# A change to a kernel

A Trainium2 kernel in raw Bass. Each change is traced through the code before it is run; then its result is given, and at the end why.

## The inputs

The reference program's inputs, by name, type and shape:

~~~text
L0_attn_a_x: float32 [4, 512, 128]
L0_attn_a_W: float32 [400, 128]
L0_attn_b_Wi: float32 [128, 128]
L0_attn_b_Wf: float32 [128, 128]
L0_attn_b_Wg: float32 [128, 128]
L0_attn_b_conv_i: float32 [128, 4]
L0_attn_b_conv_f: float32 [128, 4]
L0_attn_b_g_norm_weight: float32 [128]
L0_attn_b_Wo: float32 [128, 128]
L0_ffn_gate_w: float32 [8, 128]
L0_ffn_expert_bias: float32 [8]
L0_ffn_w1: float32 [8, 128, 352]
L0_ffn_w2: float32 [8, 352, 128]
L0_ffn_w3: float32 [8, 128, 352]
~~~

## The kernel

This version passes the check below. Parts that the changes do not touch are left out, as marked.

~~~python
from contextlib import ExitStack
import concourse.bass as bass
from concourse import mybir
F32 = mybir.dt.float32
BF16 = mybir.dt.bfloat16
I32 = mybir.dt.int32
U32 = mybir.dt.uint32
ALU = mybir.AluOpType
ACT = mybir.ActivationFunctionType
AX = mybir.AxisListType
ADD, SUB, MUL = ALU.add, ALU.subtract, ALU.mult
P = 128
B, T, C = 4, 512, 128
NT = B * T // P
TB = T // P
# ... lines 16 to 20 left out
NE, HID = 8, 352
# ... lines 22 to 24 left out
HT = NT // 2
# ... lines 26 to 52 left out
def build(nc, x, W, Wi, Wf, Wg, conv_i, conv_f, gnw, Wo, gate_w, ebias, w1, w2, w3, out):
# ... lines 54 to 59 left out
    with ExitStack() as ctx:
# ... lines 61 to 64 left out
        ps = ctx.enter_context(nc.psum_tensor("ps", [P, 8, 512], F32))
# ... lines 66 to 72 left out
        iom8 = sb("iom8", [P, NE])
        iojob = sb("iojob", [P, JOBS])
        io128 = sb("io128", [P, HT])
        carry1 = sb("carry1", [P, NE, HT])
# ... lines 77 to 82 left out
        ebt = sb("ebt", [P, NE])
        WT = sb("WT", [P, 3 * C + H])
        gwT = sb("gwT", [P, NE])
# ... lines 86 to 88 left out
        xT = sb("xT", [P, NT * P])
# ... lines 90 to 107 left out
        s_xT = sem("s_xT")
# ... lines 109 to 111 left out
        def link(ins, who="dve"):
# ... lines 113 to 119 left out
        def norm_number(n, b):
            return b if n == 0 else B + NORMS.index((n, b))
        def norm_turn(n, b):
            return norm_number(n, b) + 1
# ... lines 124 to 159 left out
        def norm_apply(n, b):
            v = nc.vector
            if n:
                v.wait_ge(s_xTp, norm_number(n - 1, b) + 1)
# ... lines 164 to 168 left out
        def norm_scalar(b, k):
            a = nc.scalar
            a.wait_ge(s_xTp, norm_number(0, b) + 1)
# ... lines 172 to 174 left out
        def turn_tensor(n, b, bank):
# ... lines 176 to 178 left out
            else:
                pe.wait_ge(s_norm, TB * (norm_number(n, b) + 1 - (0 if n == 0 else 3)))
# ... lines 181 to 183 left out
        def turn_scalar(n, b, bank):
            a = nc.scalar
            a.wait_ge(s_xTp, norm_number(n, b) + 1)
            a.activation(xT[:, 512 * b:512 * b + 512], ps[:, bank, :], ACT.Copy).then_inc(s_xT, 1)
        def hf_of(b):
            return b // 2
        L8 = sb("L8", [P, HT, NE])
        V8 = sb("V8", [P, HT, NE])
        Q8 = sb("Q8", [P, HT, NE])
        oh = sb("oh", [P, TOPK, HT, NE])
# ... lines 194 to 196 left out
        chosen = sb("chosen", [P, HT, NE], BF16)
        totE = sb("totE", [P, NE, HT])
        cumE = sb("cumE", [P, NE, HT])
        base = sb("base", [P, HT, NE])
        tiles = sb("tiles", [P, NE])
        ends = sb("ends", [P, NE])
        first = sb("first", [P, NE])
        cmp16 = sb("cmp16", [P, NE, HT])
        cmpj = sb("cmpj", [P, JOBS, NE])
        Q16 = sb("Q16", [P, TOPK, HT, NE])
# ... lines 207 to 223 left out
        w13 = room[:, 0:NE * 2 * HID].rearrange("p (e m h) -> p e m h", e=NE, m=2)
# ... lines 225 to 253 left out
        w2s = room2[:, 0:NE * len(HC) * C].rearrange("p (e k c) -> p e k c", e=NE, k=len(HC))
# ... lines 255 to 279 left out
        gwr = A[0:NE, 0, 4 * C:5 * C]
# ... lines 281 to 331 left out
        BK_S, BK_D, BK_OFF, BK_DIA, BK_T = 0, 4, 5, 6, 7
        GATE_UNITS = ((0,), (1, 2, 3))
        BOUND_UNITS = ((0,), (1,), (2, 3))
# ... lines 335 to 391 left out
        def rows_of_sync(b, slot, which, first, n, done):
            sp = nc.sync
            src = parts_d[b % 2, which, first:first + n]
            at = first % 8
# ... lines 396 to 450 left out
        def const_pool():
# ... lines 452 to 476 left out
            g.iota(iom8[:, :], [[1, NE]], base=-8, channel_multiplier=0, allow_small_or_imprecise_dtypes=True).then_inc(s_const, 1)
# ... lines 478 to 501 left out
        def weights_tensor():
# ... lines 503 to 508 left out
            pe.transpose(ps[:, 7, 3 * P + H:3 * P + H + NE], gwr[:, :], ident[0:NE, 0:NE]).then_inc(s_wT, 1)
        def turn_first_tensor(b):
            if b >= 2:
                nc.tensor.wait_ge(s_xT, b - 1)
            turn_tensor(0, b, b % 2)
        def queries_keys_tensor(b):
            pe = nc.tensor
            pe.wait_ge(s_xT, b + 1)
            if b == 0:
                pe.wait_ge(s_wTc, 2)
            for at, n in enumerate((1, 0)):
                if b:
                    pe.wait_ge(s_qk, 2 * b - 1 + at)
                pe.matmul(ps[:, 2 + n, :], WT[:, C * n:C * n + C], xT[:, T * b:T * b + T],
                          start=True, stop=True).then_inc(s_qkp, 1)
        def values_tensor(b):
# ... lines 525 to 527 left out
            for t in range(TB):
                i = TB * b + t
                ins = pe.matmul(ps[:, 4 + t // 2, 256 * (t % 2):256 * (t % 2) + C + H], xT[:, P * i:P * i + P],
# ... lines 531 to 558 left out
        def proj_scalar(b):
            a = nc.scalar
            if b == 0:
                a.wait_ge(s_wT, 1)
                a.activation(WT[:, :], ps[:, 7, 0:3 * C + H], ACT.Copy).then_inc(s_wTc, 1)
                a.activation(gwT[:, :], ps[:, 7, 3 * C + H:3 * C + H + NE], ACT.Copy).then_inc(s_wTc, 1)
# ... lines 565 to 645 left out
        def bound_scale_vector(u):
            v = nc.vector
            first, last = BOUND_UNITS[u][0], BOUND_UNITS[u][-1] + 1
            n = 2 * (last - first)
            v.wait_ge(s_mxa, u + 1)
            own, both = fs[:, first:last], mxa[:, first:last, :]
# ... lines 652 to 656 left out
            v.tensor_scalar(feps[:, first:last], own, LOG_EPS, None, MUL).then_inc(s_fs, 1)
        def first_parts_vector(b, n, steps=range(4)):
# ... lines 659 to 662 left out
            for step in steps:
# ... lines 664 to 667 left out
                elif step == 0:
                    ins = v.tensor_scalar(pt[:, 0, 0, :], qk[:, 0, b, :], scale, None, MUL)
                elif step == 1 and n == 1:
                    ins = v.tensor_tensor(rest[:, 1, :], qk[:, 1, b, :], pt[:, 1, 0, :], SUB)
                elif step == 1:
                    ins = v.scalar_tensor_tensor(rest[:, 0, :], qk[:, 0, b, :], scale, pt[:, 0, 0, :], MUL, SUB)
                elif step == 2:
# ... lines 675 to 693 left out
        def parts_scalar(b, step):
# ... lines 695 to 703 left out
            elif n == 0:
# ... lines 705 to 729 left out
        def at(U, offset, stage):
            G, n = divmod(U - offset, PAIRS)
            if 0 <= G < GROUPS and n == 0:
                stage(G)
        def heads_of(p):
            return [PLAN[u][1] for u in (2 * p, 2 * p + 1) if PLAN[u][0] == "diag"]
        X_SLOTS = {44: ('turn', 1, 0), 54: ('turn', 1, 1), 60: ('logits', 0), 64: ('ranks', 0), 71: ('number', 0), 80: ('turn', 1, 2)}
# ... lines 737 to 748 left out
        def bank_t_released(what):
# ... lines 750 to 752 left out
            elif kind == "turn":
                pe.wait_ge(s_xT, norm_number(*what[1:]) + 1)
            elif kind == "gate":
                pe.wait_ge(s_sg, what[1] + 1)
            elif kind == "means":
                pe.wait_ge(s_ms, what[1] + 1)
            else:
                pe.wait_ge({"logits": s_rd, "ranks": s_rk, "number": s_id}[kind], what[1] + 1)
# ... lines 761 to 767 left out
        def scores_tensor(G, p):
# ... lines 769 to 775 left out
            elif p == 0 and (half == 0 or G == 1):
# ... lines 777 to 783 left out
            for u in (2 * p, 2 * p + 1):
# ... lines 785 to 793 left out
                elif kind == "far":
# ... lines 795 to 800 left out
            for r in heads_of(p):
# ... lines 802 to 804 left out
                turn = bank_t_turns.index(("head", hh)) if diff_banks[hh] == BK_T else -1
                if turn == 0:
                    pe.wait_ge(s_fs, len(BOUND_UNITS))
                elif turn > 0:
                    bank_t_released(bank_t_turns[turn - 1])
                elif diff_before(hh) >= 0:
# ... lines 811 to 813 left out
                for j in range(TB):
                    pe.matmul(dst[:, P * j:P * j + P], gate_keys(G, r)[:, P * j:P * j + P], QS[:, slot, h, P * j:P * j + P],
                              start=(j == 0), stop=False, skip_group_check=True)
                pe.matmul(dst, identb[:, :], negmask[:, :, :].rearrange("p j t -> p (j t)"), start=False, stop=True,
                          skip_group_check=True).then_inc(s_D, 1)
        def off_sums_tensor(G):
# ... lines 820 to 827 left out
            for n, (i, j) in enumerate(OFF):
                for r in range(GH):
                    u, col = block_at(r, i, j)
                    ins = pe.matmul(ps[32 * r:32 * r + VW, BK_OFF, P * i:P * i + P], vp[:, b % 2, n, GH * g + r, :],
                                    PP[:, G % 2, u, col:col + P], start=(n == 0), stop=False, skip_group_check=True)
            ins.then_inc(s_pv, 1)
        def diagonal_sums_tensor(G):
# ... lines 835 to 837 left out
            for j in range(TB):
                for r in range(GH):
                    u, col = block_at(r, j, j)
                    ins = pe.matmul(ps[32 * r:32 * r + VW, BK_DIA, P * j:P * j + P], va[:, TB * b + j, GH * g + r, :],
                                    PP[:, G % 2, u, col:col + P], start=(j == 0), stop=False, skip_group_check=True)
# ... lines 843 to 1001 left out
                    hh = GH * G + r
                    g.wait_ge(s_E, hh + 1)
                    g.wait_ge(s_Q, PAIRS * G + u // 2 + 1)
                    w = PP[:, G % 2, u, :]
                    g.tensor_tensor(w, w, E[:, hh % 4, :], MUL).then_inc(s_PD, 1)
                    prepare_heads_pool(hh)
                    n = GH * (G % NG) + r - GH - 2
                    if 0 <= n < NOFF and G // NG + 1 < B:
                        decayed_pool(G // NG + 1, n)
        att.close()
        turned = sb("turned", [P, 2, 4, P])
        silu = sb("silu", [P, 2, HID])
        hid = sb("hid", [P, 2, HP])
        ysb = sb("ysb", [P, OUTS, C])
        win = sb("win", [P, 3, C])
        wout = sb("wout", [P, C])
        gn = sb("gn", [P, 1])
        gnh = sb("gnh", [P, 1])
        cw = sb("cw", [P, 2, CONV_K])
        yb = sb("yb", [P, 2, TB, TOPK, C])
        th = sb("th", [P, 2, T])
        fg = sb("fg", [P, 2, T])
        si = sb("si", [P, 2, T])
        sg = sb("sg", [P, 2, T])
        ui = sb("ui", [P, 2, T])
        rec = sb("rec", [P, 2, T])
        osq = sb("osq", [P, 2, T])
        og = sb("og", [P, 2, T])
        msq = sb("msq", [P, B, TB])
        rms = sb("rms", [P, B, TB])
        s_ww = sem("s_ww")
        s_lgp = sem("s_lgp")
        s_rd = sem("s_rd")
        s_re = sem("s_re")
        s_M = sem("s_M")
        s_rank = sem("s_rank")
        s_rk = sem("s_rk")
        s_scaled = sem("s_scaled")
        s_xs = sem("s_xs")
        s_in = sem("s_in")
        s_eq = sem("s_eq")
        s_wts = sem("s_wts")
        s_lane = sem("s_lane")
        s_idp = sem("s_idp")
        s_id = sem("s_id")
        s_job = sem("s_job")
        s_row = [sem(f"s_row{k}") for k in range(ROWS)]
        s_tp = sem("s_tp")
        s_t = sem("s_t")
        s_AB = sem("s_AB")
        s_silu = sem("s_silu")
        s_hid = sem("s_hid")
        s_yp = sem("s_yp")
        s_y = sem("s_y")
        s_ret = [sem(f"s_ret{k}") for k in range(OUTS)]
        s_back = [sem("s_back0"), sem("s_back1")]
        s_xm = sem("s_xm")
        s_wh = sem("s_wh")
        s_tap = sem("s_tap")
        s_cf = sem("s_cf")
        s_fg = sem("s_fg")
        s_ci = sem("s_ci")
        s_gnh = sem("s_gnh")
        s_raw = sem("s_raw")
        s_th = sem("s_th")
        s_si = sem("s_si")
        s_sg = sem("s_sg")
        s_u = sem("s_u")
        s_rec = sem("s_rec")
        s_og = sem("s_og")
        s_sq = sem("s_sq")
        s_ho = sem("s_ho")
        s_ms = sem("s_ms")
        s_rt = sem("s_rt")
        s_xr = sem("s_xr")
        BK_A, BK_B, BK_R, BK_Y, BK_F, BK_I, BK_X = 0, 1, 3, 4, 5, 6, 7
        TAIL = [81, 82, 85, 87]
        IN_HEADS = {'sums0': 31, 'moments0': 32, 'apply0': (34, 39), 'turn0': 44, 'sums1': 48, 'moments1': 49, 'apply1': (50, 51),
                    'turn1': 54, 'logits': 60, 'softmax': 60, 'exp': 60, 'top': 60, 'first': 62, 'second': 63, 'ranks': 64, 'weigh': 64,
                    'slots': 65, 'spread': 68, 'spread2': 68, 'high': 68, 'lanes0': 69, 'lanes1': 70, 'number': 71, 'ids': 71,
# ... lines 1082 to 1100 stand in the diff
        LAST_SLOT = {0: 23, 1: 24, 2: 23, 3: 23}
        ADDS_IN_LAST = (5, 6)
# ... lines 1103 to 1116 stand in the diff
            else:
                bank_t_released(X_USES[X_USES.index(which) - 1])
        def turn_x_tensor(n, b):
            bank_x_tensor("turn", n, b)
            turn_tensor(n, b, BK_X)
        def weights_sync():
            sp = nc.sync
            sp.wait_ge(s_part, PARTS * B)
            sp.wait_ge(s_store, STORES * B)
            sp.dma_start(w13[:, :, 0, 0:HID], w1.rearrange("e c h -> c e h")).then_inc(s_ww, 16)
            sp.dma_start(w13[:, :, 1, 0:HID], w3.rearrange("e c h -> c e h")).then_inc(s_ww, 16)
            for k, (h0, hw) in enumerate(HC):
                sp.dma_start(w2s[0:hw, :, k, :], w2[:, h0:h0 + hw, :].rearrange("e p c -> p e c")).then_inc(s_ww, 16)
# ... lines 1130 to 1142 stand in the diff
                flat = chosen[:].rearrange("p t e -> p (t e)")
                pe.matmul(ps[:, BK_X, 0:64], trib[:, :], flat, start=True, stop=True)
                pe.matmul(ps[:, BK_X, 64:128], onesb[:, :], flat, start=True, stop=True).then_inc(s_rank, 1)
            if stage == "number":
                bank_x_tensor("number", m)
                pe.wait_ge(s_in, 2 * (m + 1))
                for r in range(TOPK * HT):
                    if r % HT == 0:
                        pe.wait_ge(s_lane, TOPK * m + r // HT + 1)
                    ins = pe.matmul(ps[:, BK_X, 0:2 * JOBS], inlane[:, r, :], injobid[:, r, :, :].rearrange("p n j -> p (n j)"),
                                    start=(r == 0), stop=(r == TOPK * HT - 1))
                ins.then_inc(s_idp, 1)
        def prepare_scalar(m, stage):
            a = nc.scalar
            if stage == "exp":
                a.wait_ge(s_rd, m + 1)
                a.activation(L8[:], L8[:], ACT.Exp).then_inc(s_re, 1)
            if stage == "high":
                a.wait_ge(s_eq, m + 1)
                a.activation(injobid[:, :, 0, :], injob[:], ACT.Copy, scale=idhi[:, 0:1]).then_inc(s_in, 1)
        def prepare_vector(m, stage):
            v = nc.vector
            hf = m % 2
            def e8(ap):
                return bc(ap.unsqueeze(2), [P, HT, NE])
            def both(ap):
                return bc(ap.unsqueeze(1), [P, TOPK, HT, NE])
            def iom():
                return bc(iom8[:, :].unsqueeze(1), [P, HT, NE])
            if stage == "softmax":
                v.wait_ge(s_lgp, m + 1)
# ... lines 1174 to 1180 stand in the diff
                v.wait_ge(s_re, m + 1)
                link(v.tensor_reduce(m1[:, :], L8[:], AX.X, ADD))
                link(v.reciprocal(m1[:, :], m1[:, :]))
                link(v.tensor_tensor(L8[:], L8[:], e8(m1[:, :]), MUL))
                link(v.tensor_tensor(V8[:], L8[:], bc(ebt[:, :].unsqueeze(1), [P, HT, NE]), ADD))
            for k in range(TOPK):
                if stage != ("first", "second")[k]:
                    continue
                link(v.tensor_reduce(m1[:, :], V8[:], AX.X, ALU.max))
                link(v.tensor_tensor(Q8[:], V8[:], e8(m1[:, :]), ALU.is_equal))
                link(v.tensor_tensor(Q8[:], Q8[:], iom(), MUL))
                link(v.tensor_reduce(m2[:, :], Q8[:], AX.X, ALU.min))
                link(v.tensor_tensor(oh[:, k], iom(), e8(m2[:, :]), ALU.is_equal))
                if k == 0:
                    link(v.scalar_tensor_tensor(V8[:], oh[:, 0], NEG, V8[:], MUL, ADD))
                else:
                    v.tensor_tensor(chosen[:], oh[:, 0], oh[:, 1], ADD).then_inc(s_M, 1)
            if stage == "weigh":
                link(v.tensor_tensor(Q16[:], oh[:], both(L8[:]), MUL))
                if m:
                    v.wait_ge(s_xs, STORED * m)
                v.tensor_reduce(wts[:], Q16[:, 1], AX.X, ADD).then_inc(s_wts, 1)
                v.tensor_reduce(xhw[:, HT * hf:HT * hf + HT, C], Q16[:, 0], AX.X, ADD).then_inc(s_scaled, 1)
                v.wait_ge(s_wts, m + 1)
                v.wait_ge(s_scaled, m + 1)
            if stage == "slots":
                v.wait_ge(s_rank, m + 1)
                rank = ps[:, BK_X, 0:64].rearrange("p (t e) -> p t e", e=NE)
                tot = ps[:, BK_X, 64:128].rearrange("p (t e) -> p e t", e=NE)
                link(v.tensor_copy(totE[:], tot))
                link(v.tensor_tensor_scan(cumE[:].rearrange("p e t -> p (e t)"), carry1[:].rearrange("p e t -> p (e t)"),
                                          totE[:].rearrange("p e t -> p (e t)"), 0.0, MUL, ADD))
                link(v.tensor_tensor(cmp16[:], bc(cumE[:, :, HT - 1:HT], [P, NE, HT]), bc(io128[:, :].unsqueeze(1), [P, NE, HT]), ALU.is_gt))
                link(v.tensor_reduce(tiles[:, :], cmp16[:], AX.X, ADD))
                link(v.tensor_tensor_scan(ends[:, :], ones[:, 0:NE], tiles[:, :], 0.0, MUL, ADD))
                link(v.tensor_tensor(first[:, :], ends[:, :], tiles[:, :], SUB))
                link(v.tensor_tensor(cumE[:], cumE[:], totE[:], SUB))
                link(v.scalar_tensor_tensor(cumE[:], bc(first[:, :].unsqueeze(2), [P, NE, HT]), float(P), cumE[:], MUL, ADD))
                v.tensor_tensor(base[:], rank, cumE[:].rearrange("p e t -> p t e"), ADD).then_inc(s_rk, 1)
                v.wait_ge(s_rk, m + 1)
            if stage == "spread":
                link(v.tensor_tensor(Q16[:], oh[:], both(base[:]), MUL))
                link(v.tensor_reduce(slotf[:], Q16[:], AX.X, ADD))
                link(v.tensor_copy(sloti[:], slotf[:]))
                link(v.tensor_scalar(jobi[:], sloti[:], 7, None, ALU.logical_shift_right))
                link(v.tensor_copy(jobof[:], jobi[:]))
                link(v.scalar_tensor_tensor(lane[:], jobof[:], -float(P), slotf[:], MUL, ADD))
            if stage == "spread2":
                flat = jobof[:].rearrange("p k t -> p (k t)")
                wide = [P, TOPK * HT, JOBS]
                v.tensor_tensor(injob[:], bc(iojob[:, :].unsqueeze(1), wide), bc(flat.unsqueeze(2), wide), ALU.is_equal).then_inc(s_eq, 1)
                v.wait_ge(s_eq, m + 1)
                v.tensor_tensor(injobid[:, :, 1, :], injob[:], bc(idlo[:].rearrange("p k t -> p (k t)").unsqueeze(2), wide), MUL).then_inc(s_in, 1)
            for k in range(TOPK):
                if stage != f"lanes{k}":
                    continue
                half = [P, HT, P]
                v.tensor_tensor(inlane[:, HT * k:HT * k + HT, :], bc(iolane[:, :].unsqueeze(1), half),
                                bc(lane[:, k, :].unsqueeze(2), half), ALU.is_equal).then_inc(s_lane, 1)
            if stage == "ids":
                v.wait_ge(s_idp, m + 1)
                link(v.tensor_copy(idh[:, :], ps[:, BK_X, 0:JOBS]))
                link(v.tensor_tensor(idf[:, :], ps[:, BK_X, JOBS:2 * JOBS], idh[:, :], ADD))
                link(v.scalar_tensor_tensor(padf[:, :], idf[:, :], 0.0, idpad[:, :], ALU.is_equal, MUL))
                link(v.scalar_tensor_tensor(idf[:, :], idf[:, :], -float(TOPK * HT), padf[:, :], ADD, ADD))
                link(v.tensor_copy(id_out[:, hf, :], idf[:, :]))
                v.tensor_scalar(id_in[:, hf, :], idf[:, :], float(TOPK * HT * P - 1), None, ALU.min).then_inc(s_id, 1)
            if stage == "experts":
                link(v.tensor_tensor(cmpj[:], bc(iojob[:, :].unsqueeze(2), [P, JOBS, NE]), bc(ends[:, :].unsqueeze(1), [P, JOBS, NE]), ALU.is_ge))
                link(v.tensor_reduce(jobf[:, :], cmpj[:], AX.X, ADD))
                link(v.tensor_scalar(jobf[:, :], jobf[:, :], float(NE - 1), None, ALU.min))
                v.tensor_copy(job_expert[:, hf, :], jobf[:, :]).then_inc(s_job, 1)
        VECTOR_STAGES = ("softmax", "top", "first", "second", "weigh", "slots", "spread", "spread2", "lanes0", "lanes1", "ids", "experts")
        def prepare_heads_tensor(U):
            for b in range(3):
                if U == IN_HEADS[f"turn{b}"]:
                    turn_x_tensor(1, b)
            for stage in ("logits", "ranks", "number"):
                if U == IN_HEADS[stage]:
                    prepare_tensor(0, stage)
        def prepare_heads_scalar(U, exp):
            if exp and U == IN_HEADS["exp"]:
                prepare_scalar(0, "exp")
            if exp and U == IN_HEADS["high"] + 1:
                prepare_scalar(0, "high")
            for b in range(3):
                if not exp and U in IN_HEADS[f"apply{b}"]:
                    norm_scalar(b, IN_HEADS[f"apply{b}"].index(U))
            for b in range(3):
                if not exp and U + (2 if b < 2 else 1) == IN_HEADS[f"turn{b}"]:
                    turn_scalar(1, b, BK_X)
        def prepare_heads_vector(U):
# ... lines 1273 to 1277 left out
            for stage in VECTOR_STAGES:
                if U == IN_HEADS[stage]:
                    prepare_vector(0, stage)
# ... lines 1281 to 1285 left out
        def rows_sync(m):
            sp = nc.sync
            flat = xs_d[m].rearrange("(p i k) c -> p i k c", p=P, i=HT)
            for half in range(2):
# ... lines 1290 to 1292 left out
                else:
                    sp.wait_ge(s_norm, TB * (norm_number(n, b) + 1 - 3))
# ... lines 1295 to 1367 left out
            a.activation(turned[:, n % 2, c0:c1, :].rearrange("p c l -> p (c l)"), ps[:, BK_R, P * c0:P * c1], ACT.Copy).then_inc(s_t, 1)
        experts = {}
        def load_expert(J):
            m, s = divmod(J, JOBS)
            experts[J] = nc.tensor.value_load(job_expert[0:1, m % 2, s:s + 1], min_val=0, max_val=NE - 1)
        def up_tensor(J):
            pe = nc.tensor
            m, s = divmod(J, JOBS)
            n = turns(J)
            if s == 0 and m not in BEHIND:
                load_expert(J)
            e = experts[J]
            if s < 2:
                pe.wait_ge(s_t, n)
            if J:
                pe.wait_ge(s_silu, J)
            pe.matmul(ps[:, BK_A, 0:HID], turned[:, n % 2, 3, :], w13[:, bass.ds(e, 1), 0, :].squeeze(1), start=True, stop=True).then_inc(s_AB, 1)
            if J >= 2 and s < 2:
                pe.wait_ge(s_hid, J - 1)
            pe.matmul(ps[:, BK_B + J % 2, 0:HID], turned[:, n % 2, 3, :], w13[:, bass.ds(e, 1), 1, :].squeeze(1), start=True, stop=True).then_inc(s_AB, 1)
            if s + 1 == JOBS and m + 1 in BEHIND:
                pe.wait_ge(s_job, m + 2)
                load_expert(J + 1)
            if s + 1 < JOBS:
                load_expert(J + 1)
        def down_tensor(J):
            pe = nc.tensor
            m, s = divmod(J, JOBS)
            n = steps(m, s + 1)
            e = experts[J]
            if s == 0:
                pe.wait_ge(s_t, n)
            if J:
                pe.wait_ge(s_y, J)
            for c, (h0, hw) in enumerate(HC):
                ins = pe.matmul(ps[:, BK_Y, 0:P], turned[0:hw, n % 2, c, :], w2s[0:hw, bass.ds(e, 1), c, :].squeeze(1),
                                start=(c == 0), stop=(c == len(HC) - 1))
            ins.then_inc(s_yp, 1)
        def job_tensor(J):
            pe = nc.tensor
            m, s = divmod(J, JOBS)
            if J == 0:
                pe.wait_ge(s_ww, 16 * 5)
                for U in range(PAIRS * GROUPS - 3, PAIRS * GROUPS):
                    abs_done(pe, U)
                pe.wait_ge(s_E, GROUPS * GH)
            if s == 0 and m not in BEHIND:
                pe.wait_ge(s_job, m + 1)
                turn_tensor_step(m, -2)
            up_tensor(J)
            if s == 0 and m not in BEHIND:
                turn_tensor_step(m, -1)
            turn_tensor_step(m, s)
            if s >= 2 or m in BEHIND:
                down_tensor(J - 2)
            between_tensor(m, s)
            if s == JOBS - 1 and m + 1 not in BEHIND:
                turn_tensor_step(m, JOBS)
                down_tensor(J - 1)
                down_tensor(J)
                for s in range(JOBS, LAST_SLOT[m]):
                    between_tensor(m, s)
        def between_tensor(m, s):
            if m == 0:
                if s == IN_FIRST["turn"]:
                    turn_x_tensor(1, 3)
                at = IN_FIRST
            elif m < 3:
                at = IN_LATER[m]
                for k in range(2):
                    b = 2 * m - 2 + k
                    if s == at["turn x"][k]:
                        turn_x_tensor(2, b)
                for k in range(2):
                    b = 2 * m - 2 + k
                    if s == at["project"][k]:
                        project_tensor(b)
                    if s == at["finish"][k]:
                        finish_tensor(b)
                    if s == at["turn y"][k]:
# ... lines 1448 to 1454 stand in the diff
            a = nc.scalar
            a.wait_ge(s_AB, 2 * J + 1)
            if J >= 2 and J % JOBS < 1:
                a.wait_ge(s_hid, J - 1)
            a.activation(silu[:, J % 2, :], ps[:, BK_A, 0:HID], ACT.Silu, scale=rows[:, J % ROWS, C:CW]).then_inc(s_silu, 1)
        def take_out_scalar(J):
            a = nc.scalar
            a.wait_ge(s_yp, J + 1)
            if J >= OUTS:
                a.wait_ge(s_ret[J % OUTS], 16 * (J // OUTS))
            a.activation(ysb[:, J % OUTS, :], ps[:, BK_Y, 0:P], ACT.Copy).then_inc(s_y, 1)
        def job_scalar(J):
            m, s = divmod(J, JOBS)
            if s == 0 and m not in BEHIND:
                turn_scalar_step(m, -2)
            silu_scalar(J)
            if s == 0 and m not in BEHIND:
                turn_scalar_step(m, -1)
            turn_scalar_step(m, s)
            if s >= 2 or m in BEHIND:
                take_out_scalar(J - 2)
            between_scalar(m, s)
            if s == JOBS - 1 and m + 1 not in BEHIND:
                turn_scalar_step(m, JOBS)
                take_out_scalar(J - 1)
                take_out_scalar(J)
                for s in range(JOBS, LAST_SLOT[m]):
                    between_scalar(m, s)
        def between_scalar(m, s):
            if m == 0:
                at = IN_FIRST
                if s == at["turn"]:
                    turn_scalar(1, 3, BK_X)
            elif m < 3:
                at = IN_LATER[m]
                for k in range(2):
                    b = 2 * m - 2 + k
                    if s == at["tanh"][k]:
                        tanh_scalar(b)
                    if s == at["silu"][k]:
                        silu_in_scalar(b)
                    if s == at["taken x"][k]:
                        turn_scalar(2, b, BK_X)
                for k in range(2):
                    b = 2 * m - 2 + k
                    if s == at["taps"][k]:
                        taps_scalar(b)
                    if s == at["squares"][k]:
                        squares_scalar(b)
                    if s == at["taken y"][k]:
                        turn_scalar(3, b, BK_X)
            else:
                return
            if s == at["exp"]:
                prepare_scalar(m + 1, "exp")
            if s == at["high"]:
                prepare_scalar(m + 1, "high")
        def mix_vector(J):
            v = nc.vector
            m, s = divmod(J, JOBS)
            v.wait_ge(s_silu, J + 1)
            v.wait_ge(s_AB, 2 * J + 2)
            if J >= 2 and s < 1:
                v.wait_ge(s_tp, steps(*divmod(J - 2, JOBS)) + 1)
            v.scalar_tensor_tensor(hid[:, J % 2, 0:HID], silu[:, J % 2, :], rows[:, J % ROWS, C:CW], ps[:, BK_B + J % 2, 0:HID],
                                   MUL, MUL).then_inc(s_hid, 1)
        def job_vector(J):
            v = nc.vector
            m, s = divmod(J, JOBS)
            if J == 0:
                v.wait_ge(s_D, GROUPS * GH)
                link(v.memset(hid[:, :, HID:HP], 0.0))
            mix_vector(J)
            between_vector(m, s)
            if s == JOBS - 1:
                for s in range(JOBS, LAST_SLOT[m]):
                    between_vector(m, s)
        def between_vector(m, s):
            if m == 0:
                at = IN_FIRST
                if s == at["stats"]:
                    norm_stats(1, 3)
                if s == at["apply"]:
# ... lines 1538 to 1540 left out
            elif m < 3:
                at = IN_LATER[m]
                for k in range(2):
                    b = 2 * m - 2 + k
                    if s == at["apply x"][k]:
# ... lines 1546 to 1548 left out
                    if s == at["stats x"][k]:
# ... lines 1550 to 1560 left out
                for k in range(2):
# ... lines 1562 to 1564 left out
                    if s == at["stats y"][k]:
                        norm_stats(3, b)
                    if s == at["apply y"][k]:
# ... lines 1568 to 1575 left out
            for stage in VECTOR_STAGES:
                place = at["spread"] if stage == "spread2" else at["lanes"][int(stage[-1])] if stage[:-1] == "lanes" else at[stage]
                if s == place:
                    prepare_vector(m + 1, stage)
# ... lines 1580 to 1593 left out
        def project_tensor(b):
            pe = nc.tensor
            pe.wait_ge(s_xT, norm_number(2, b) + 1)
            if b == 0:
                pe.wait_ge(s_wh, 16 * 7)
            for k, bank in enumerate((BK_F, BK_I)):
# ... lines 1600 to 1603 left out
                pe.matmul(ps[:, bank, :], win[:, k, :], xT[:, T * b:T * b + T], start=True, stop=True).then_inc(s_raw, 1)
            bank_x_tensor("gate", b)
            pe.matmul(ps[:, BK_X, :], win[:, 2, :], xT[:, T * b:T * b + T], start=True, stop=True).then_inc(s_raw, 1)
        def taps_scalar(b):
# ... lines 1608 to 1613 left out
            for k, (bank, to) in enumerate(((BK_F, fg), (BK_I, ui))):
# ... lines 1615 to 1617 left out
            a.activation(sg[:, b % 2, :], ps[:, BK_X, :], ACT.Silu).then_inc(s_sg, 1)
        def conv_vector(b, k):
            v = nc.vector
            bank, to, done = ((BK_F, fg, s_cf), (BK_I, ui, s_ci))[k]
# ... lines 1622 to 1662 left out
        def out_bank(b):
            return BK_I if b % 2 else BK_F
        def finish_tensor(b):
# ... lines 1666 to 1673 left out
            for t in range(TB):
                ins = pe.matmul(ps[:, BK_X, t:t + 1], osq[:, b % 2, P * t:P * t + P], ones[:, 0:1], start=True, stop=True)
            ins.then_inc(s_ho, 1)
        def means_vector(b):
            v = nc.vector
            v.wait_ge(s_ho, b + 1)
            v.tensor_scalar(msq[:, b, :], ps[:, BK_X, 0:TB], 1.0 / C, LN_EPS, MUL, ADD).then_inc(s_ms, 1)
# ... lines 1681 to 1690 left out
        def between_pool(m, s):
            if m == 0 and s == IN_FIRST["root"]:
# ... lines 1693 to 1845 left out
~~~

## The check

Each version is built for the chip and then run in the instruction-level simulator with its race detector on. The run must end, and the outputs must be finite and agree with the reference within bounds. A version can fail by a data race, a semaphore race, a deadlock, NaN or inf, wrong values, a read of memory that it has not written, or a refusal by the build. The simulator fills memory that was never written with NaN and refuses most reads of bytes that still belong to an earlier tile.

## Change 1, to the kernel above

~~~diff
--- before.py
+++ after.py
@@ -1082,19 +1082,19 @@
                     'experts': 73, 'sums2': 73, 'moments2': 74, 'apply2': (77, 78), 'turn2': 80}
         FIRST_FETCH = 58
         ROOTS_IN_HEADS = {26: 0, 39: 1, 59: 2}
-        IN_FIRST = {'stats': 4, 'apply': 6, 'turn': 7, 'logits': 8, 'softmax': 9, 'exp': 9, 'top': 10, 'first': 10, 'second': 11,
+        IN_FIRST = {'stats': 4, 'apply': 6, 'turn': 7, 'logits0': 5, 'logits': 8, 'softmax': 9, 'exp': 9, 'top': 10, 'first': 10, 'second': 11,
                     'ranks': 12, 'weigh': 12, 'slots': 13, 'spread': 15, 'lanes': (15, 16), 'number': 17, 'ids': 17, 'experts': 19,
                     'taps': 19, 'root': 1, 'high': 16}
         IN_SECOND = {'add x': (4, 5), 'stats x': (4, 5), 'apply x': (5, 6), 'turn x': (6, 8), 'project': (7, 9), 'taps': (7, 9),
                      'conv f': (7, 10), 'tanh': (8, 11), 'conv i': (8, 11), 'gate': (8, 11), 'silu': (8, 11), 'recur': (9, 12),
                      'squares': (10, 13), 'finish': (11, 14), 'means': (11, 13), 'out': (13, 14), 'stats y': (13, 15), 'apply y': (14, 16),
-                     'turn y': (15, 17), 'logits': 18, 'softmax': 19, 'exp': 19, 'top': 19, 'first': 19, 'second': 19, 'ranks': 21,
+                     'turn y': (15, 17), 'logits0': 16, 'logits': 18, 'softmax': 19, 'exp': 19, 'top': 19, 'first': 19, 'second': 19, 'ranks': 21,
                      'weigh': 20, 'slots': 21, 'spread': 22, 'lanes': (22, 23), 'number': 23, 'ids': 23, 'experts': 23, 'root x': (1, 2),
                      'rms': (9, 11), 'root y': (11, 12), 'high': 22, 'taken x': (6, 8), 'taken y': (15, 17)}
         IN_THIRD = {'add x': (0, 1), 'stats x': (0, 2), 'apply x': (2, 3), 'turn x': (3, 5), 'project': (4, 6), 'taps': (4, 6),
                     'conv f': (4, 7), 'tanh': (5, 9), 'conv i': (5, 8), 'gate': (5, 8), 'silu': (6, 9), 'recur': (6, 9),
                     'squares': (7, 10), 'finish': (9, 10), 'means': (8, 11), 'out': (9, 12), 'stats y': (10, 12), 'apply y': (11, 13),
-                    'turn y': (12, 14), 'logits': 15, 'softmax': 16, 'exp': 16, 'top': 16, 'first': 16, 'second': 16, 'ranks': 17,
+                    'turn y': (12, 14), 'logits0': 13, 'logits': 15, 'softmax': 16, 'exp': 16, 'top': 16, 'first': 16, 'second': 16, 'ranks': 17,
                     'weigh': 16, 'slots': 17, 'spread': 17, 'lanes': (18, 18), 'number': 19, 'ids': 19, 'experts': 19, 'root x': (-1, 0),
                     'rms': (7, 8), 'root y': (8, 9), 'high': 18, 'taken x': (3, 5), 'taken y': (12, 14)}
         IN_LATER = {1: IN_SECOND, 2: IN_THIRD}
@@ -1103,14 +1103,14 @@
         BEHIND = (1, 3)
         X_USES = [("turn", 1, 0), ("turn", 1, 1), ("logits", 0), ("ranks", 0), ("number", 0), ("turn", 1, 2)]
         for s in range(JOBS):
-            X_USES += [use for key, use in (("turn", ("turn", 1, 3)), ("logits", ("logits", 1)), ("ranks", ("ranks", 1)), ("number", ("number", 1)))
+            X_USES += [use for key, use in (("turn", ("turn", 1, 3)), ("ranks", ("ranks", 1)), ("number", ("number", 1)))
                        if IN_FIRST[key] == s]
         for m, table in IN_LATER.items():
             for s in range(JOBS + 3):
                 X_USES += [("turn", 2, 2 * m - 2 + k) for k in range(2) if table["turn x"][k] == s]
                 X_USES += [use for k in range(2) for key, use in (("project", ("gate", 2 * m - 2 + k)), ("finish", ("means", 2 * m - 2 + k)),
                                                                  ("turn y", ("turn", 3, 2 * m - 2 + k))) if table[key][k] == s]
-                X_USES += [(key, m + 1) for key in ("logits", "ranks", "number") if table[key] == s]
+                X_USES += [(key, m + 1) for key in ("ranks", "number") if table[key] == s]
         def bank_x_tensor(*which):
             if which in bank_t_turns:
                 bank_t_released(bank_t_turns[bank_t_turns.index(which) - 1])
@@ -1130,13 +1130,23 @@
         def prepare_tensor(m, stage):
             pe = nc.tensor
             n, hf = 1 + 2 * (m // 2), m % 2
-            if stage == "logits":
+            if stage == "logits" and m == 0:
                 pe.wait_ge(s_xT, norm_number(n, 2 * hf + 1) + 1)
                 bank_x_tensor("logits", m)
                 for i in range(HT):
                     ii = HT * hf + i
                     ins = pe.matmul(ps[:, BK_X, NE * i:NE * i + NE], xT[:, P * ii:P * ii + P], gwT[:, :], start=True, stop=True)
                 ins.then_inc(s_lgp, 1)
+            elif stage in ("logits0", "logits"):
+                b = 2 * hf + (stage == "logits")
+                pe.wait_ge(s_xT, norm_number(n, b) + 1)
+                pe.wait_ge(s_rd, m)
+                for i in range(TB * (b % 2), TB * (b % 2) + TB):
+                    ii = HT * hf + i
+                    ins = pe.matmul(ps[:, BK_Y, P + NE * i:P + NE * i + NE], xT[:, P * ii:P * ii + P], gwT[:, :], start=True, stop=True,
+                                    skip_group_check=True)
+                if stage == "logits":
+                    ins.then_inc(s_lgp, 1)
             if stage == "ranks":
                 pe.wait_ge(s_M, m + 1)
                 bank_x_tensor("ranks", m)
@@ -1174,7 +1184,7 @@
                 if m == 0:
                     v.wait_ge(s_eb, 16)
                     v.wait_ge(s_const, NCONST)
-                lgt = ps[:, BK_X, 0:64].rearrange("p (t e) -> p t e", e=NE)
+                lgt = (ps[:, BK_Y, P:P + 64] if m else ps[:, BK_X, 0:64]).rearrange("p (t e) -> p t e", e=NE)
                 link(v.tensor_reduce(m1[:, :], lgt, AX.X, ALU.max))
                 v.tensor_tensor(L8[:], lgt, e8(m1[:, :]), SUB).then_inc(s_rd, 1)
             if stage == "top":
@@ -1448,7 +1458,7 @@
                         turn_x_tensor(3, b)
             else:
                 return
-            for stage in ("logits", "ranks", "number"):
+            for stage in ("logits0", "logits", "ranks", "number"):
                 if s == at[stage]:
                     prepare_tensor(m + 1, stage)
         def silu_scalar(J):
~~~

### Trace

1. The diff in order.
 - Slot tables: a key `logits0` is added to `IN_FIRST` (5), `IN_SECOND` (16) and `IN_THIRD` (13). All other keys keep their slots.
 - `X_USES`: the entries `("logits", 1)`, `("logits", 2)` and `("logits", 3)` disappear from the turn order of bank 7.
 - `prepare_tensor`: m = 0 keeps bank `BK_X` = 7. For m ≥ 1, two stages write `ps[:, BK_Y, P + NE*i : ...]`, bank 4, under waits on `s_xT` and `s_rd`. Only the second increments `s_lgp`.
 - `prepare_vector` "softmax": `lgt` is bank 4, columns 128:192, for m ≥ 1.
 - `between_tensor`: the stage tuple gains `logits0`.

2. Do the tables and dispatch reach each stage once? `between_tensor(m, s)` calls `prepare_tensor(m + 1, stage)`, so m + 1 is 1, 2 or 3. Slots are 5/8, 16/18 and 13/15, all below `LAST_SLOT`. `prepare_heads_tensor` names only "logits", "ranks" and "number" for m = 0, and the m = 0 arm is unchanged. `VECTOR_STAGES` has no `logits0`. This closes.

3. Is the input of `logits0` ready?
 - m = 1: n = 1, hf = 1, b = 2. The wait is `s_xT >= norm_number(1, 2) + 1`, and that turn is issued at U = 80 in the heads, before slot 5.
 - m = 2: n = 3, b = 0. Its turn y is at slot 15 and `logits0` at 16.
 - m = 3: n = 3, b = 2. Its turn y is at slot 12 and `logits0` at 13.
 The second stage uses b = 3, 1, 3, turned at slots 7, 17 and 14, ahead of 8, 18 and 15. Each wait names the needed copy, and the producing turn is issued earlier on the same queue.

4. Are all columns written? `range(TB * (b % 2), TB * (b % 2) + TB)` gives i = 0..3 for even b and 4..7 for odd b. Columns run 128 + 8i, so 128:160 and then 160:192. With `ii = 8*hf + i`, m = 1 reads xT tiles 8..11 and 12..15. The softmax reads 128:192, all 64 values. The matmuls are [128, 8] fp32 outputs within one bank, legal for TensorE.

5. Does the bank 7 chain still hold without the logits entries? For m = 1 the order becomes turn (1, 3) at 7, then ranks at 12. `bank_x_tensor("ranks", 1)` waits for the `s_xT` of turn (1, 3), the previous user of bank 7. No logits reader remains in that bank for m ≥ 1. The chain closes.

6. Do the semaphore counts agree? `s_lgp` gains one for each m, and softmax waits on `m + 1` through printed code. `s_rd` is incremented once per softmax; `pe.wait_ge(s_rd, m)` for m = 1 needs 1, given in the heads at U = 60. For m = 2 it needs 2, given by softmax 1 at slot 9 of half 0, long before slot 16 of half 1. No cycle appears.

7. Who else uses bank 4 during the jobs? `down_tensor` writes `ps[:, BK_Y, 0:P]` and `take_out_scalar` reads the same 128 columns. The bytes 0:128 and 128:192 are disjoint. `down_tensor` opens and finishes its whole accumulation group in one call, so no logits matmul's `start=True` lands in the middle of it. Logits are single matmuls and never accumulate, so a later down's `start=True` clears bits and leaves their data in place. Values are safe on that account.

8. Does the bank itself carry an unordered pair? Take J = 5, m = 0. PE runs `down_tensor(3)`, with `pe.wait_ge(s_y, 3)`, then `ins.then_inc(s_yp, 1)` making `s_yp` 4. Next comes `between_tensor(0, 5)`, whose `logits0` waits on `s_xT` for (1, 2) and on `s_rd >= 1`, both satisfied by older work. It then writes bank 4, columns 128:160, on all partitions. ScalarE's `take_out_scalar(3)` does `a.wait_ge(s_yp, 4)` and reads bank 4, columns 0:128. Its completion is `s_y` = 4, which PE awaits only in `down_tensor(4)` of job 6. Nothing makes the logits matmul follow that read, nor the read follow the matmul. The Trainium skill's PSUM page says a TensorE write and a ScalarE read in one bank × quadrant collide even at disjoint columns, raising `PSUM_COLLISION`. So disjoint bytes do not close this.

9. Is the second stage any different? At J = 8, `down_tensor(6)` raises `s_yp` to 7 and `logits` follows with waits on `s_xT` for (1, 3) and `s_rd >= 1`. `take_out_scalar(6)` reads under `s_yp >= 7`. ScalarE's copy for turn (1, 3) belongs to slot 7 and precedes that take-out in its queue, so the `s_xT` wait does not cover it. Same open pair.

10. Does the softmax read collide as well? At J = 9, VectorE runs `mix_vector(9)`, which waits for `s_AB >= 20`, hence after `up_tensor(9)`. Softmax then waits for `s_lgp >= 2` and reads bank 4 twice, ending with `s_rd` = 2. PE after `up_tensor(9)` issues `turn_tensor_step(0, 9)`, whose lines are left out, then `down_tensor(7)`. The latter's printed wait is `s_y >= 7`, a ScalarE take-out; `s_rd` appears nowhere in it. A hidden wait in the turn step on a `hid` tile would concern mix 9 at latest, which precedes softmax in the VectorE queue, so it could not prove the softmax read finished. This is a second open pair, VectorE read against TensorE write.

11. A middle and a late trip: m = 1 slots 16 and 18, m = 2 slots 13 and 15. Each follows `down_tensor(J - 2)` directly. PE has no wait on the matching `s_y` before writing bank 4; the `s_xT` waits refer to copies made at slots 15, 17, 12 and 14, all ahead of the take-out in question. The pattern repeats in every half.

12. Does initial ownership of bank 4 matter? It was `BK_D` during attention; `job_tensor(0)` waits for `s_E` at its full count, and the first logits write comes five jobs later. This does not add a fault.

13. Weighing: inputs, columns, counts and bank 7 turns close. The open accesses found are the bank 4 conflicts, first at slot 5 between the `logits0` matmuls and `take_out_scalar(3)`, then between softmax and `down_tensor`. They are unordered on every schedule, whether or not timing makes them overlap. The values would be right, so a pass is left only if the detector judges by bytes alone. The forecast is a data race through a PSUM bank conflict.

Verdict before the run: it fails with a data race (chance of passing: 13 in 100).

### Result

The version failed with a data race.

~~~text
PsumBankConflict: PSUM bank conflict (core 0): Activation READ(ps) and the earlier PE WRITE(ps) both use PSUM bank 4, partitions 0-31, and nothing orders them: the earlier instruction is PE instruction #1680 and engine Activation is only synchronized with PE instructions through #1676.
Prior Instruction I-4961 :  PE Matmult out=[dt.float32@ps_set+2200:[[4096, 128], [1, 8]]] in=[dt.float32@gwT_set:[[8, 128], [1, 8]], dt.float32@xT_set+1408:[[2048, 128], [1, 128]]] start_tensor_calc=True stop_tensor_calc=True tile_size=(128, 128) tile_position=(0, 0) 
Current Instruction I-2006 : ACT Activation wait:S[s_yp]>=4 out=[dt.float32@ysb_set+384:[[1024, 128], [1, 128]]] in=[dt.float32@ps_set+2048:[[4096, 128], [1, 128]], 0, 1, 0] func=ActivationFunctionType.Copy  update:S[s_y]++1
~~~

## Trying a fix

Step 8 found it: I-4961 is the `logits0` matmul into bank 4, I-2006 is `take_out_scalar(3)`, waiting for `s_yp` 4. Steps 9 to 11 name its kin. The logits need the finished take-out's `s_y`; the first `down_tensor` after them needs the softmax's `s_rd`.

~~~diff
--- before.py
+++ after.py
@@ -1142,4 +1142,6 @@
                 pe.wait_ge(s_xT, norm_number(n, b) + 1)
                 pe.wait_ge(s_rd, m)
+                slots = IN_FIRST if m == 1 else IN_LATER[m - 1]
+                pe.wait_ge(s_y, JOBS * (m - 1) + slots[stage] - 1)
                 for i in range(TB * (b % 2), TB * (b % 2) + TB):
                     ii = HT * hf + i
@@ -1410,4 +1412,6 @@
             if J:
                 pe.wait_ge(s_y, J)
+            if m < 3 and s + 1 == (IN_LATER[m] if m else IN_FIRST)["logits"]:
+                pe.wait_ge(s_rd, m + 2)
             for c, (h0, hw) in enumerate(HC):
                 ins = pe.matmul(ps[:, BK_Y, 0:P], turned[0:hw, n % 2, c, :], w2s[0:hw, bass.ds(e, 1), c, :].squeeze(1),
~~~

At slot 8 the logits wait for `s_y` 7, after `take_out_scalar(6)`. `down_tensor(7)` in job 9 waits for `s_rd` 2, so take-out 7 also follows the softmax reads. That softmax needs only `up_tensor(9)` and `silu_scalar(9)`, both issued earlier, so no cycle appears. The later halves repeat this pattern. The remaining risk is a hidden wait in the left-out turn steps, or a second fault behind the first; a pass is likely. Chance of passing: 87 in 100.

The patched version passed the check.

The pass confirms that the reported pair is ordered; no message reported the softmax pair, and neither hunk ran alone. On a chip the patched version was not run. It cures the fault and gives up the overlap of logits with the take-out and of `down_tensor` with the softmax. The forecast's "needs only" is false: the softmax also waits for `s_lgp`. Its "later halves" is too wide: half m = 3 issues no logits.

## Why change 1 failed

The deciding rule is on the Trainium skill's PSUM page: a TensorE write and a ScalarE or VectorE read may not use one bank × quadrant together, even at disjoint columns. Before the change, logits used bank 7, where `bank_x_tensor` ordered each use after the previous one's reader.

By that page a chip is harmed if the two overlap: it raises `PSUM_COLLISION`, and the reader mostly gets wrong data (not run).

The trace in hindsight. Step 8 decided it: it named the pair and the bank as the message does. Two wordings slip: step 7 calls the column ranges 0:128 and 128:192 bytes, and step 11's "in every half" is too wide, since `between_tensor` returns for m = 3 and issues no logits there. The result settles step 13's doubt: the detector judges by bank, not by bytes alone.

The pairs of steps 9, 10 and 11 were not reported separately. The printed waits support them, and the patched version orders them too. Step 10 also argued about the left-out `turn_tensor_step`, which was a guess.

To carry over. When a new matmul is put into spare columns of a PSUM bank that another engine uses, check that any two accesses to that bank in the same quadrants by different engines are ordered, reads and writes alike, those of the new result's reader included. Disjoint columns do not suffice, and the evacuation's own wait does not cover a new matmul issued after the one it waits for.
